# A change to a kernel

A Trainium2 kernel in raw Bass. Each change is traced through the code before it is run; then its result is given, and at the end why.

## The inputs

From the reference program:

~~~python
kernel_name = 'mk_adj_preln_d4_adj_r2_5a9217'
~~~

The reference program's inputs, by name, type and shape:

~~~text
x: float32 [2048, 128]
adj: float32 [2048, 2048]
L0_gnn_weight: float32 [128, 128]
L0_gnn_att_weight: float32 [4, 64]
L2_gnn_W: float32 [3, 128, 128]
L3_gnn_W: float32 [128, 128]
L3_gnn_a: float32 [1, 256]
~~~

## The kernel

This version passes the check below. Parts that the changes do not touch are left out, as marked.

~~~python
import concourse.bass as bass
from concourse import mybir
from contextlib import ExitStack
F32 = mybir.dt.float32
F32R = mybir.dt.float32r
BF16 = mybir.dt.bfloat16
ALU = mybir.AluOpType
ACT = mybir.ActivationFunctionType
AX_X = mybir.AxisListType.X
P = 128
N = 2048
T = N // P
D = 128
H = 4
F = D // H
F1 = F + 1
HALF = N // 2
HT = T // 2
BANK = 512
PW = 3 * D + 2
PC = 3 * D + 1
EPS = 1e-5
TINY = 1.2e-38
KB = 1024
LOW = 1.25
def gnn_stack(nc, x, adj, w0, att0, w2, w3, a3, out):
    ctx = ExitStack()
    with ctx:
        def at(name, kb, shape, dt=F32):
            return nc.alloc_sbuf_tensor_at(name, shape, dt, offset=int((kb + LOW) * KB))
        def sem(name):
            return ctx.enter_context(nc.semaphore(name))
        A = at("A", 0, [P, T, N], BF16)
        ATr = at("ATr", 0, [P, T, HALF], F32R)
        AT = at("AT", 64, [P, T, N], BF16)
        X = at("X", 128, [P, T, D])
        WH = at("WH", 136, [P, T, H, F1])
        B = 144.5
# ... lines 39 to 45 left out
        whc = [at(f"whc_{e}", B + 2.25 * e, [P, T, F1]) for e in range(2)]
        oT = [at(f"oT_{e}", B + 5 + 4 * e, [F1, HALF]) for e in range(2)]
        pmB = at("pmB", B + 13, [P, N])
        p2B = at("p2B", B + 21, [P, N])
        ub = [at(f"ub_{b}", B + 29 + 4 * b, [P, HALF]) for b in range(2)]
        vb = [at(f"vb_{b}", B + 37 + 4 * b, [P, HALF]) for b in range(2)]
        pb = [at(f"pb_{b}", B + 45 + 4 * b, [P, HALF]) for b in range(2)]
        diag = [at(f"diag_{b}", B + 53 + 2 * b, [P, BANK]) for b in range(2)]
        O = at("O", B + 57, [P, T, H, F1])
        Os = at("Os", B + 29, [P, T, H, F1])
# ... lines 56 to 73 left out
        XW = at("XW", 204, [P, T, D])
# ... lines 75 to 80 left out
        def const(name, shape, dt=F32):
            size = 1
            for n in shape[1:]:
                size *= n
            size = -(-size * (2 if dt == BF16 else 4) // 32) * 32
            t = nc.alloc_sbuf_tensor_at(name, shape, dt, offset=int(top[0]))
            top[0] += size
            return t
        ident = const("ident", [P, P])
        identb = const("identb", [P, P], BF16)
        ones = const("ones", [P, P])
        zeros = const("zeros", [P, P], BF16)
        W3 = const("W3", [P, D])
# ... lines 94 to 100 left out
        pcol = const("pcol", [P, T, H])
        ccol = const("ccol", [P, T, H])
        cmax = const("cmax", [P, T, H])
        mcol = const("mcol", [P, T, H])
        tcol = const("tcol", [P, T, H])
        cmin = const("cmin", [P, H])
        pmcol = const("pmcol", [P, H, T])
        p2col = const("p2col", [P, H, T])
        c2col = const("c2col", [P, H, T])
        c1col = const("c1col", [P, H, T])
        cc = [const(f"cc_{e}", [P, T]) for e in range(2)]
        cc2 = [const(f"cc2_{e}", [P, T]) for e in range(2)]
        wsum = const("wsum", [P, H, F1])
# ... lines 114 to 119 left out
        bank = [ctx.enter_context(nc.psum_tensor(f"bank{i}", [P, BANK], F32)) for i in range(8)]
# ... lines 121 to 125 left out
        const_ready = sem("const_ready")
# ... lines 127 to 137 left out
        wsum_ready = sem("wsum_ready")
        logits_ready = sem("logits_ready")
        diag_ready = sem("diag_ready")
        bc_bank = sem("bc_bank")
        bc_copied = sem("bc_copied")
        at_bank = sem("at_bank")
        at_copied = sem("at_copied")
        guard_ready = sem("guard_ready")
        cur_ready = sem("cur_ready")
        uv_ready = sem("uv_ready")
        uv_free = sem("uv_free")
        p_ready = sem("p_ready")
        p_free = sem("p_free")
        oT_ready = sem("oT_ready")
        o_turned = sem("o_turned")
        o_kept = sem("o_kept")
# ... lines 154 to 162 left out
        num_bank = sem("num_bank")
        num_free = sem("num_free")
        dT_ready = sem("dT_ready")
        rec_ready = sem("rec_ready")
        att_ready = sem("att_ready")
        att_free = sem("att_free")
# ... lines 169 to 172 left out
        pmax = sem("pmax")
# ... lines 174 to 180 left out
        CREDIT = {uv_free: 2, p_free: 2, oT_ready: 4, o_turned: 2, o_kept: 2, at_copied: 4, mm_copied: 2,
                  num_bank: 4, num_free: 4, att_ready: 2, att_free: 2}
        def apart(engine):
            engine.sem_inc(passed, 1)
        def steps(engine, lead, follow, turn=None):
# ... lines 186 to 203 left out
            def load(it, b):
                sp.dma_start(a32[b][:, :], adj[bass.ds(it * P, P), :]).then_inc(a_loaded[b], 16)
# ... lines 206 to 215 left out
        def _(pool):
            for free, count in CREDIT.items():
                pool.sem_inc(free, count)
            nc.gpsimd.memset(ones[:, :], 1.0).then_inc(const_ready, 1)
            nc.gpsimd.memset(zeros[:, :], 0.0).then_inc(const_ready, 1)
            nc.gpsimd.memset(power[:, :], -0.5).then_inc(const_ready, 1)
            nc.gpsimd.memset(WH[:, :, :, F:F1], 1.0).then_inc(const_ready, 1)
            pool.wait_ge(const_ready, 4)
            nc.gpsimd.affine_select(out=ident[:, :], in_=ones[:, :], compare_op=ALU.is_equal, fill=0.0, base=0,
                                    pattern=[[-1, P]], channel_multiplier=1).then_inc(const_ready, 1)
            pool.wait_ge(const_ready, 5)
            nc.gpsimd.tensor_copy(identb[:, :], ident[:, :]).then_inc(const_ready, 1)
            def rstd_of(layer):
                pool.wait_ge(var_ready, layer + 1)
                nc.gpsimd.tensor_tensor(rstd[:, :], var[:, :], power[:, :], ALU.pow).then_inc(rstd_ready, 1)
            def diagonal(dst, col, n):
                if not isinstance(n, int) or n >= 2:
                    pool.wait_ge(bc_bank, n - 1)
                if not isinstance(n, int):
                    apart(pool)
                nc.gpsimd.tensor_tensor(dst[:, :].rearrange("p (t q) -> p t q", q=P),
                                        ident[:, :].unsqueeze(1).to_broadcast([P, 4, P]),
                                        col.unsqueeze(2).to_broadcast([P, 4, P]), ALU.mult).then_inc(diag_ready, 1)
            rstd_of(0)
            pool.wait_ge(logits_ready, 1)
            for n in range(16):
                diagonal(diag[n % 2], c1col[:, n // 4, 4 * (n % 4):4 * (n % 4) + 4], n)
            pool.wait_ge(guard_ready, 1)
            pool.wait_ge(bc_copied, 16)
            with pool.Fori(0, 2) as g:
                for e in range(2):
                    h = 2 * g + e
                    pool.wait_ge(oT_ready, 4 * g + 2 * e + 2)
                    nc.gpsimd.tensor_copy(whc[e][:, :, :], WH[:, :, bass.ds(h, 1), :].rearrange("p t o f -> p t (o f)")).then_inc(cur_ready, 1)
                    nc.gpsimd.tensor_copy(cc[e][:, :], c1col[:, bass.ds(h, 1), :].rearrange("p o t -> p (o t)")).then_inc(cur_ready, 1)
                    nc.gpsimd.tensor_copy(cc2[e][:, :], c2col[:, bass.ds(h, 1), :].rearrange("p o t -> p (o t)")).then_inc(cur_ready, 1)
                    for half in range(2):
                        for k in range(4):
                            col = (pmcol, p2col)[k // 2]
                            t0 = HT * half + 4 * (k % 2)
                            diagonal(diag[k % 2], col[:, bass.ds(h, 1), t0:t0 + 4].rearrange("p o t -> p (o t)"),
                                     16 + 16 * g + 8 * e + 4 * half + k)
            rstd_of(1)
            rstd_of(2)
            rstd_of(3)
            pool.wait_ge(logits_ready, 2)
            n0 = 48
            for k in range(8):
                diagonal(diag3[k % 2], (c3, r3)[k // 4][:, 4 * (k % 4):4 * (k % 4) + 4], n0 + k)
            pool.wait_ge(bc_bank, n0 + 8)
            pool.wait_ge(bc_copied, n0 + 8)
            def z_step(jt, s=None):
                for q in range(2):
# ... lines 269 to 294 left out
        def _(act):
# ... lines 296 to 302 left out
            def turn_h(dst, use):
                for q in range(4):
                    act.wait_ge(hT_banks, 4 * use + q + 1)
                    nc.scalar.copy(dst[:, q * BANK:(q + 1) * BANK], bank[q][:, :]).then_inc(hT_ready, 1)
            turn_h(hT0, 0)
            for n in range(16):
                act.wait_ge(bc_bank, n + 1)
                nc.scalar.copy(cB[n // 4][:, (n % 4) * BANK:(n % 4 + 1) * BANK], bank[4 + n % 2][:, :]).then_inc(bc_copied, 1)
            with act.Fori(0, HT) as g:
                for b in range(2):
                    act.wait_ge(a_loaded[b], 16 * g + 16)
                    nc.scalar.copy(A[:, bass.ds(2 * g + b, 1), :].rearrange("p o n -> p (o n)"), a32[b][:, :]).then_inc(a_ready, 1)
            with act.Fori(0, 2) as g:
                for e in range(2):
                    for half in range(2):
                        u = 4 * g + 2 * e + half
                        for k in range(4):
                            n = 16 + 4 * u + k
                            lo = HALF * half + BANK * (k % 2)
                            act.wait_ge(bc_bank, n + 1)
                            nc.scalar.copy((pmB, p2B)[k // 2][:, lo:lo + BANK], bank[4 + k % 2][:, :]).then_inc(bc_copied, 1)
                        act.wait_ge(bc_copied, 16 + 4 * u + 4)
                        act.wait_ge(cur_ready, 6 * g + 3 * e + 3)
                        hs = slice(HALF * half, HALF * half + HALF)
                        for jt in range(T):
                            act.wait_ge(uv_free, T * u + jt + 1)
                            nc.scalar.activation(ub[jt % 2][:, :], pmB[:, hs], ACT.Exp, bias=cc[e][:, jt:jt + 1]).then_inc(uv_ready, 1)
                            nc.scalar.activation(vb[jt % 2][:, :], p2B[:, hs], ACT.Exp, bias=cc2[e][:, jt:jt + 1]).then_inc(uv_ready, 1)
                        act.wait_ge(p_free, T * u + T + 2)
                        act.wait_ge(o_turned, u + 1)
                        nc.scalar.copy(oT[half][:, 0:BANK], bank[2 * half][0:F1, :])
                        nc.scalar.copy(oT[half][:, BANK:HALF], bank[2 * half + 1][0:F1, :]).then_inc(oT_ready, 1)
            def products(dst, base):
                with act.Fori(0, HT) as g:
                    for b in range(2):
                        act.wait_ge(mm_bank, base + 2 * g + b + 1)
                        nc.scalar.copy(dst[:, bass.ds(2 * g + b, 1), :].rearrange("p o n -> p (o n)"),
                                       bank[b][:, 0:PC]).then_inc(mm_copied, 1)
# ... lines 341 to 382 left out
        def _(pe):
            def turn_h(src, layer, use):
                pe.wait_ge(h_ready, layer + 1)
                for t in range(T):
                    last = nc.tensor.transpose(bank[t // 4][:, P * (t % 4):P * (t % 4) + P], src[:, t, :], ident[:, :])
                    if t % 4 == 3:
                        last.then_inc(hT_banks, 1)
            def broadcast(dg, n, b):
                pe.wait_ge(diag_ready, n + 1)
                if not isinstance(n, int) or n >= 2:
                    pe.wait_ge(bc_copied, n - 1)
                nc.tensor.matmul(bank[4 + b][:, :], ones[:, :], dg[b][:, :], start=True, stop=True).then_inc(bc_bank, 1)
            pe.wait_ge(const_ready, 6)
            turn_h(h0, 0, 0)
# ... lines 397 to 415 left out
            with pe.Fori(0, HT) as g:
                for b in range(2):
                    it = 2 * g + b
                    pe.wait_ge(a_ready, it + 1)
                    for grp in range(2):
                        pe.wait_ge(at_copied, 2 * it + grp + 1)
                        for k in range(8):
                            jt = 8 * grp + k
# ... lines 424 to 427 left out
            pe.wait_ge(at_copied, 2 * T + 4)
            pe.wait_ge(wsum_ready, 1)
            with pe.Fori(0, 2) as g:
                for e in range(2):
                    for half in range(2):
                        u = 4 * g + 2 * e + half
                        for k in range(4):
                            broadcast(diag, 16 + 4 * u + k, k % 2)
                        pe.wait_ge(cur_ready, 6 * g + 3 * e + 3)
                        pe.wait_ge(oT_ready, u + 3)
                        for jt in range(T):
                            pe.wait_ge(p_ready, T * u + jt + 1)
                            for c in range(2):
                                last = nc.tensor.matmul(bank[2 * half + c][0:F1, :], whc[e][:, jt, :],
                                                        pb[jt % 2][:, BANK * c:BANK * c + BANK],
                                                        start=jt == 0, stop=jt == T - 1)
                            last.then_inc(p_free, 1)
                        pe.wait_ge(oT_ready, u + 5)
                        pe.wait_ge(o_kept, u + 1)
                        for t in range(HT):
                            last = nc.tensor.matmul(bank[6 + half][:, F1 * t:F1 * t + F1], oT[half][:, P * t:P * t + P],
                                                    ident[0:F1, 0:F1], start=True, stop=True)
                        last.then_inc(o_turned, 1)
            def product(adjacency, pieces, number):
                pe.wait_ge(pieces_ready, number + 1)
                base = T * number
                with pe.Fori(0, HT) as g:
                    for b in range(2):
                        i = 2 * g + b
                        pe.wait_ge(mm_copied, base + i + 1)
                        for kt in range(T):
                            last = nc.tensor.matmul(bank[b][:, 0:PC], adjacency[:, kt, bass.ds(i * P, P)],
                                                    pieces[:, kt, 0:PC], start=kt == 0, stop=kt == T - 1)
                        last.then_inc(mm_bank, 1)
# ... lines 462 to 520 left out
        def _(dve):
            done = [0]
            def then(instruction):
                done[0] += 1
                instruction.then_inc(vec, 1)
                dve.wait_ge(vec, done[0])
# ... lines 527 to 544 left out
            def split(src, dst, rest):
                then(nc.vector.tensor_copy(dst[:, :, 0:D], src))
                then(nc.vector.tensor_tensor(rest[:, :, :], src, dst[:, :, 0:D], ALU.subtract))
                then(nc.vector.tensor_copy(dst[:, :, D:2 * D], rest[:, :, :]))
                nc.vector.tensor_tensor(dst[:, :, 2 * D:3 * D], rest[:, :, :], dst[:, :, D:2 * D],
                                        ALU.subtract).then_inc(pieces_ready, 1)
# ... lines 551 to 569 left out
            nc.vector.tensor_scalar(c2col[:, :, :], c1col[:, :, :], 0.2, None, ALU.mult).then_inc(logits_ready, 1)
            dve.wait_ge(wsum_bank, 1)
            nc.vector.tensor_copy(wsum[:, :, :].rearrange("p h f -> p (h f)"), bank[7][:, 0:H * F1]).then_inc(wsum_ready, 1)
            for h in range(H):
                dve.wait_ge(bc_copied, 4 * h + 4)
                then(nc.vector.tensor_reduce(cmin[:, h:h + 1], cB[h][:, :], AX_X, ALU.min))
                then(nc.vector.tensor_scalar(cmin[:, h:h + 1], cmin[:, h:h + 1], 1.0, None, ALU.subtract))
                then(nc.vector.tensor_scalar(cB[h][:, :], cB[h][:, :], cmin[:, h:h + 1], None, ALU.subtract))
            for it in range(T):
                for grp in range(2):
                    dve.wait_ge(at_bank, 2 * it + grp + 1)
                    nc.vector.tensor_copy(AT[:, 8 * grp:8 * grp + 8, P * it:P * it + P],
                                          bankb[2 * (it % 2) + grp][:, :].rearrange("p (j i) -> p j i", j=8)
                                          ).then_inc(at_copied, 1)
                for h in range(H):
                    last = nc.vector.tensor_tensor_reduce(out=junk[:, :], in0=A[:, it, :], in1=cB[h][:, :], scale=1.0,
# ... lines 586 to 596 left out
            nc.vector.tensor_tensor(p2col[:, :, :].rearrange("p h t -> p t h"), tcol[:, :, :], mcol[:, :, :],
                                    ALU.subtract).then_inc(guard_ready, 1)
            dve.wait_ge(at_copied, 2 * T + 4)
            with dve.Fori(0, 2) as g:
                for e in range(2):
                    for half in range(2):
                        u = 4 * g + 2 * e + half
                        for jt in range(T):
                            n = T * u + jt
                            b = jt % 2
                            dve.wait_ge(uv_ready, 2 * n + 2)
                            nc.vector.tensor_tensor(ub[b][:, :], ub[b][:, :], vb[b][:, :], ALU.max).then_inc(pmax, 1)
                            dve.wait_ge(pmax, n + 1)
                            dve.wait_ge(p_free, n + 1)
                            nc.vector.tensor_tensor(pb[b][:, :], ub[b][:, :], AT[:, jt, HALF * half:HALF * half + HALF],
                                                    ALU.min).then_inc(p_ready, 1)
                            dve.wait_ge(p_ready, n + 1)
                            dve.sem_inc(uv_free, 1)
                        dve.wait_ge(o_turned, u + 3)
                        nc.vector.tensor_copy(O[:, HT * half:HT * half + HT, bass.ds(2 * g + e, 1), :].rearrange("p t o f -> p t (o f)"),
                                              bank[6 + half][:, 0:HT * F1].rearrange("p (t f) -> p t f", f=F1)
                                              ).then_inc(o_kept, 1)
            dve.wait_ge(o_kept, 8 + 2)
            Ow, Osw = (t[:, :, :, :].rearrange("p t h f -> p t (h f)") for t in (O, Os))
            then(nc.vector.tensor_scalar(tcol[:, :, :].unsqueeze(3), O[:, :, :, F:F1], 0.0, None, ALU.is_equal))
            then(nc.vector.tensor_tensor(Os[:, :, :, :], tcol[:, :, :].unsqueeze(3).to_broadcast([P, T, H, F1]),
                                         wsum[:, :, :].unsqueeze(1).to_broadcast([P, T, H, F1]), ALU.mult))
            then(nc.vector.tensor_tensor(Ow, Ow, Osw, ALU.add))
            then(nc.vector.reciprocal(tcol[:, :, :].unsqueeze(3), O[:, :, :, F:F1]))
            then(nc.vector.tensor_tensor(O[:, :, :, 0:F], O[:, :, :, 0:F],
                                         tcol[:, :, :].unsqueeze(3).to_broadcast([P, T, H, F]), ALU.mult))
            X4 = X[:, :, :].rearrange("p t (h f) -> p t h f", h=H)
            then(nc.vector.tensor_tensor(X4, X4, O[:, :, :, 0:F], ALU.add))
# ... lines 630 to 684 left out
            def second_half():
                dve.wait_ge(num_bank, 2 * T + 4)
                narrow(1, range(T))
# ... lines 688 to 694 left out
_INS = ["x", "adj", "L0_gnn_weight", "L0_gnn_att_weight", "L2_gnn_W", "L3_gnn_W", "L3_gnn_a"]
def kernel(**inputs):
# ... lines 697 to 702 left out
    for name in _INS:
        a = np.ascontiguousarray(inputs[name])
        arrays[f"in_{name}"] = a
        args.append(nc.dram_tensor(f"in_{name}", a.shape, mb.dt.from_np(a.dtype), kind="ExternalInput").ap())
    args.append(nc.dram_tensor("out_0", (N, D), mb.dt.float32, kind="ExternalOutput").ap())
# ... lines 708 to 711 left out
~~~

## The check

Each version is built for the chip and then run in the instruction-level simulator with its race detector on. The run must end, and the outputs must be finite and agree with the reference within bounds. A version can fail by a data race, a semaphore race, a deadlock, NaN or inf, wrong values, a read of memory that it has not written, or a refusal by the build. The simulator fills memory that was never written with NaN and refuses most reads of bytes that still belong to an earlier tile.

## Change 1, to the kernel above

~~~diff
--- before.py
+++ after.py
@@ -3,6 +3,7 @@
 from contextlib import ExitStack
 F32 = mybir.dt.float32
 F32R = mybir.dt.float32r
+I32 = mybir.dt.int32
 BF16 = mybir.dt.bfloat16
 ALU = mybir.AluOpType
 ACT = mybir.ActivationFunctionType
@@ -19,6 +20,9 @@
 BANK = 512
 PW = 3 * D + 2
 PC = 3 * D + 1
+WC = H * F1 + H
+CHUNKS = ((0, 5), (5, 10), (10, 16))
+NC = len(CHUNKS)
 EPS = 1e-5
 TINY = 1.2e-38
 KB = 1024
@@ -34,7 +38,8 @@
         ATr = at("ATr", 0, [P, T, HALF], F32R)
         AT = at("AT", 64, [P, T, N], BF16)
         X = at("X", 128, [P, T, D])
-        WH = at("WH", 136, [P, T, H, F1])
+        WX = at("WX", 136, [P, T, WC])
+        WH = WX[:, :, 0:H * F1].rearrange("p t (h f) -> p t h f", f=F1)
         B = 144.5
         a32 = [at(f"a32_{b}", B + 8 * b, [P, N]) for b in range(2)]
         cB = [at(f"cB_{h}", B + 16 + 8 * h, [P, N]) for h in range(H)]
@@ -52,6 +57,21 @@
         pb = [at(f"pb_{b}", B + 45 + 4 * b, [P, HALF]) for b in range(2)]
         diag = [at(f"diag_{b}", B + 53 + 2 * b, [P, BANK]) for b in range(2)]
         O = at("O", B + 57, [P, T, H, F1])
+        Oc = at("Oc", 136, [P, T, H, F1])
+        slots = at("slots", B + 16, [P, T, T])
+        slotb = at("slotb", B + 42, [P, T, T], BF16)
+        G = [at(f"G_{b}", B + 4 * b, [P, T, P], BF16) for b in range(2)]
+        zc = [at(f"zc_{b}", B + 8 + 6 * b, [P, NC, H, P]) for b in range(2)]
+        pc = [at(f"pc_{b}", B + 20 + 6 * b, [P, NC, H, P]) for b in range(2)]
+        wc = [at(f"wc_{b}", B + 32 + 1.75 * b, [P, NC, WC]) for b in range(2)]
+        ATc = [at(f"ATc_{b}", B + 35.5 + 0.75 * b, [P, NC, P], BF16) for b in range(2)]
+        mB = [at(f"mB_{b}", B + 37 + 2 * b, [P, H * P]) for b in range(2)]
+        rows = [at(f"rows_{b}", B + 44 + 4 * b, [P, 2, H, P]) for b in range(2)]
+        rest0 = at("rest0", B + 52, [P, 4, WC])
+        tri = at("tri", B + 54.25, [P, P], BF16)
+        iota = at("iota", B + 54.5, [P, P], BF16)
+        some = at("some", B + 54.75, [P, T, T], BF16)
+        whp = at("whp", B + 55.25, [P, T, 3, WC], BF16)
         Os = at("Os", B + 29, [P, T, H, F1])
         acc = at("acc", B + 15, [P, T, PC])
         pcs = at("pcs", B + 39.5, [P, T, PW], BF16)
@@ -90,6 +110,9 @@
         identb = const("identb", [P, P], BF16)
         ones = const("ones", [P, P])
         zeros = const("zeros", [P, P], BF16)
+        onesb = const("onesb", [P, P], BF16)
+        over = const("over", [P, 1])
+        dense = const("dense", [P, 1], I32)
         W3 = const("W3", [P, D])
         a3B = const("a3B", [P, 2, D])
         W2 = const("W2", [P, 3, D])
@@ -142,6 +165,28 @@
         bc_copied = sem("bc_copied")
         at_bank = sem("at_bank")
         at_copied = sem("at_copied")
+        pieces0_ready = sem("pieces0_ready")
+        edge_bank = sem("edge_bank")
+        some_ready = sem("some_ready")
+        rank_bank = sem("rank_bank")
+        iota_ready = sem("iota_ready")
+        over_ready = sem("over_ready")
+        over_bank = sem("over_bank")
+        choice = sem("choice")
+        g_ready = sem("g_ready")
+        gathered = sem("gathered")
+        w_copied = sem("w_copied")
+        e_copied = sem("e_copied")
+        rows_ready = sem("rows_ready")
+        rows_bank = sem("rows_bank")
+        m_copied = sem("m_copied")
+        zc_ready = sem("zc_ready")
+        zc_leaky = sem("zc_leaky")
+        zc_less = sem("zc_less")
+        zc_exp = sem("zc_exp")
+        pc_ready = sem("pc_ready")
+        pc_used = sem("pc_used")
+        oc_copied = sem("oc_copied")
         guard_ready = sem("guard_ready")
         cur_ready = sem("cur_ready")
         uv_ready = sem("uv_ready")
@@ -179,9 +224,30 @@
         passed = sem("passed")
         stored = sem("stored")
         CREDIT = {uv_free: 2, p_free: 2, oT_ready: 4, o_turned: 2, o_kept: 2, at_copied: 4, mm_copied: 2,
-                  num_bank: 4, num_free: 4, att_ready: 2, att_free: 2}
+                  some_ready: 2, gathered: 2, w_copied: 2, e_copied: 2, rows_bank: 4, zc_less: 2, pc_ready: 2,
+                  pc_used: 2, oc_copied: 2, num_bank: 4, num_free: 4, att_ready: 2, att_free: 2}
         def apart(engine):
             engine.sem_inc(passed, 1)
+        def choose(engine, by_slots, over_all):
+            engine.wait_ge(choice, 2)
+            flag = engine.alloc_register("dense_" + str(engine.engine).split(".")[-1])
+            engine.reg_load(flag, dense[0:1, 0:1])
+            with engine.If_ne(flag, 0):
+                over_all()
+            with engine.Else():
+                by_slots()
+        def rounds(engine, lead, follow):
+            lead(0, 0)
+            for it in range(2):
+                lead(it + 1, (it + 1) % 2)
+                follow(it, it % 2)
+            with engine.Fori(1, HT - 1) as g:
+                for b in range(2):
+                    lead(2 * g + b + 1, (b + 1) % 2)
+                    follow(2 * g + b, b)
+            lead(T - 1, 1)
+            follow(T - 2, 0)
+            follow(T - 1, 1)
         def steps(engine, lead, follow, turn=None):
             lead(0, 0, 0)
             for half in range(2):
@@ -220,10 +286,11 @@
             nc.gpsimd.memset(zeros[:, :], 0.0).then_inc(const_ready, 1)
             nc.gpsimd.memset(power[:, :], -0.5).then_inc(const_ready, 1)
             nc.gpsimd.memset(WH[:, :, :, F:F1], 1.0).then_inc(const_ready, 1)
-            pool.wait_ge(const_ready, 4)
+            nc.gpsimd.memset(onesb[:, :], 1.0).then_inc(const_ready, 1)
+            pool.wait_ge(const_ready, 5)
             nc.gpsimd.affine_select(out=ident[:, :], in_=ones[:, :], compare_op=ALU.is_equal, fill=0.0, base=0,
                                     pattern=[[-1, P]], channel_multiplier=1).then_inc(const_ready, 1)
-            pool.wait_ge(const_ready, 5)
+            pool.wait_ge(const_ready, 6)
             nc.gpsimd.tensor_copy(identb[:, :], ident[:, :]).then_inc(const_ready, 1)
             def rstd_of(layer):
                 pool.wait_ge(var_ready, layer + 1)
@@ -240,21 +307,60 @@
             pool.wait_ge(logits_ready, 1)
             for n in range(16):
                 diagonal(diag[n % 2], c1col[:, n // 4, 4 * (n % 4):4 * (n % 4) + 4], n)
-            pool.wait_ge(guard_ready, 1)
-            pool.wait_ge(bc_copied, 16)
-            with pool.Fori(0, 2) as g:
-                for e in range(2):
-                    h = 2 * g + e
-                    pool.wait_ge(oT_ready, 4 * g + 2 * e + 2)
-                    nc.gpsimd.tensor_copy(whc[e][:, :, :], WH[:, :, bass.ds(h, 1), :].rearrange("p t o f -> p t (o f)")).then_inc(cur_ready, 1)
-                    nc.gpsimd.tensor_copy(cc[e][:, :], c1col[:, bass.ds(h, 1), :].rearrange("p o t -> p (o t)")).then_inc(cur_ready, 1)
-                    nc.gpsimd.tensor_copy(cc2[e][:, :], c2col[:, bass.ds(h, 1), :].rearrange("p o t -> p (o t)")).then_inc(cur_ready, 1)
-                    for half in range(2):
-                        for k in range(4):
-                            col = (pmcol, p2col)[k // 2]
-                            t0 = HT * half + 4 * (k % 2)
-                            diagonal(diag[k % 2], col[:, bass.ds(h, 1), t0:t0 + 4].rearrange("p o t -> p (o t)"),
-                                     16 + 16 * g + 8 * e + 4 * half + k)
+            pool.wait_ge(bc_bank, 16)
+            nc.gpsimd.affine_select(out=tri[:, :], in_=onesb[:, :], compare_op=ALU.is_ge, fill=0.0, base=0,
+                                    pattern=[[1, P]], channel_multiplier=-1).then_inc(pieces0_ready, 1)
+            count = 1
+            for q in range(4):
+                ts = slice(4 * q, 4 * q + 4)
+                for k, (dst, x0, x1) in enumerate((
+                        (whp[:, ts, 0, :], WX[:, ts, :], None),
+                        (rest0[:, :, :], WX[:, ts, :], whp[:, ts, 0, :]),
+                        (whp[:, ts, 1, :], rest0[:, :, :], None),
+                        (whp[:, ts, 2, :], rest0[:, :, :], whp[:, ts, 1, :]))):
+                    if x1 is None:
+                        step = nc.gpsimd.tensor_copy(dst, x0)
+                    else:
+                        step = nc.gpsimd.tensor_tensor(dst, x0, x1, ALU.subtract)
+                    step.then_inc(pieces0_ready, 1)
+                    count += 1
+                    pool.wait_ge(pieces0_ready, count)
+            def over_all():
+                pool.wait_ge(guard_ready, 1)
+                pool.wait_ge(bc_copied, 16)
+                with pool.Fori(0, 2) as g:
+                    for e in range(2):
+                        h = 2 * g + e
+                        pool.wait_ge(oT_ready, 4 * g + 2 * e + 2)
+                        nc.gpsimd.tensor_copy(whc[e][:, :, :], WH[:, :, bass.ds(h, 1), :].rearrange("p t o f -> p t (o f)")).then_inc(cur_ready, 1)
+                        nc.gpsimd.tensor_copy(cc[e][:, :], c1col[:, bass.ds(h, 1), :].rearrange("p o t -> p (o t)")).then_inc(cur_ready, 1)
+                        nc.gpsimd.tensor_copy(cc2[e][:, :], c2col[:, bass.ds(h, 1), :].rearrange("p o t -> p (o t)")).then_inc(cur_ready, 1)
+                        for half in range(2):
+                            for k in range(4):
+                                col = (pmcol, p2col)[k // 2]
+                                t0 = HT * half + 4 * (k % 2)
+                                diagonal(diag[k % 2], col[:, bass.ds(h, 1), t0:t0 + 4].rearrange("p o t -> p (o t)"),
+                                         16 + 16 * g + 8 * e + 4 * half + k)
+                pool.wait_ge(bc_bank, 48)
+            def row_diagonals(it, b):
+                for k, col in enumerate((pcol, mcol)):
+                    pool.wait_ge(rows_bank, 2 * it + k + 1)
+                    if not isinstance(it, int):
+                        apart(pool)
+                    nc.gpsimd.tensor_tensor(rows[b][:, k, :, :],
+                                            ident[:, :].unsqueeze(1).to_broadcast([P, H, P]),
+                                            col[:, bass.ds(it, 1), :].rearrange("p o h -> p (o h)").unsqueeze(2)
+                                            .to_broadcast([P, H, P]), ALU.mult).then_inc(rows_ready, 1)
+            def less_m(it, b):
+                pool.wait_ge(m_copied, it + 1)
+                pool.wait_ge(zc_leaky, it + 1)
+                z = zc[b][:, :, :, :].rearrange("p c h i -> p c (h i)")
+                nc.gpsimd.tensor_tensor(z, z, mB[b][:, :].unsqueeze(1).to_broadcast([P, NC, H * P]),
+                                        ALU.subtract).then_inc(zc_less, 1)
+            def by_slots():
+                rounds(pool, row_diagonals, less_m)
+                pool.sem_inc(diag_ready, 32)
+            choose(pool, by_slots, over_all)
             rstd_of(1)
             rstd_of(2)
             rstd_of(3)
@@ -312,26 +418,60 @@
                 for b in range(2):
                     act.wait_ge(a_loaded[b], 16 * g + 16)
                     nc.scalar.copy(A[:, bass.ds(2 * g + b, 1), :].rearrange("p o n -> p (o n)"), a32[b][:, :]).then_inc(a_ready, 1)
-            with act.Fori(0, 2) as g:
-                for e in range(2):
-                    for half in range(2):
-                        u = 4 * g + 2 * e + half
-                        for k in range(4):
-                            n = 16 + 4 * u + k
-                            lo = HALF * half + BANK * (k % 2)
-                            act.wait_ge(bc_bank, n + 1)
-                            nc.scalar.copy((pmB, p2B)[k // 2][:, lo:lo + BANK], bank[4 + k % 2][:, :]).then_inc(bc_copied, 1)
-                        act.wait_ge(bc_copied, 16 + 4 * u + 4)
-                        act.wait_ge(cur_ready, 6 * g + 3 * e + 3)
-                        hs = slice(HALF * half, HALF * half + HALF)
-                        for jt in range(T):
-                            act.wait_ge(uv_free, T * u + jt + 1)
-                            nc.scalar.activation(ub[jt % 2][:, :], pmB[:, hs], ACT.Exp, bias=cc[e][:, jt:jt + 1]).then_inc(uv_ready, 1)
-                            nc.scalar.activation(vb[jt % 2][:, :], p2B[:, hs], ACT.Exp, bias=cc2[e][:, jt:jt + 1]).then_inc(uv_ready, 1)
-                        act.wait_ge(p_free, T * u + T + 2)
-                        act.wait_ge(o_turned, u + 1)
-                        nc.scalar.copy(oT[half][:, 0:BANK], bank[2 * half][0:F1, :])
-                        nc.scalar.copy(oT[half][:, BANK:HALF], bank[2 * half + 1][0:F1, :]).then_inc(oT_ready, 1)
+            def over_all():
+                with act.Fori(0, 2) as g:
+                    for e in range(2):
+                        for half in range(2):
+                            u = 4 * g + 2 * e + half
+                            for k in range(4):
+                                n = 16 + 4 * u + k
+                                lo = HALF * half + BANK * (k % 2)
+                                act.wait_ge(bc_bank, n + 1)
+                                nc.scalar.copy((pmB, p2B)[k // 2][:, lo:lo + BANK], bank[4 + k % 2][:, :]).then_inc(bc_copied, 1)
+                            act.wait_ge(bc_copied, 16 + 4 * u + 4)
+                            act.wait_ge(cur_ready, 6 * g + 3 * e + 3)
+                            hs = slice(HALF * half, HALF * half + HALF)
+                            for jt in range(T):
+                                act.wait_ge(uv_free, T * u + jt + 1)
+                                nc.scalar.activation(ub[jt % 2][:, :], pmB[:, hs], ACT.Exp, bias=cc[e][:, jt:jt + 1]).then_inc(uv_ready, 1)
+                                nc.scalar.activation(vb[jt % 2][:, :], p2B[:, hs], ACT.Exp, bias=cc2[e][:, jt:jt + 1]).then_inc(uv_ready, 1)
+                            act.wait_ge(p_free, T * u + T + 2)
+                            act.wait_ge(o_turned, u + 1)
+                            nc.scalar.copy(oT[half][:, 0:BANK], bank[2 * half][0:F1, :])
+                            nc.scalar.copy(oT[half][:, BANK:HALF], bank[2 * half + 1][0:F1, :]).then_inc(oT_ready, 1)
+            def slot_logits(it, b):
+                act.wait_ge(gathered, it + 3)
+                act.wait_ge(pc_used, it + 1)
+                nc.scalar.copy(wc[b][:, :, :].rearrange("p c w -> p (c w)"), bank[b][:, 0:NC * WC]).then_inc(w_copied, 1)
+                act.wait_ge(rows_bank, 2 * it + 6)
+                act.wait_ge(zc_less, it + 1)
+                nc.scalar.copy(mB[b][:, :], bank[5][:, :]).then_inc(m_copied, 1)
+                act.wait_ge(w_copied, it + 3)
+                act.wait_ge(pc_ready, it + 1)
+                for c in range(NC):
+                    for h in range(H):
+                        last = nc.scalar.activation(zc[b][:, c, h, :], bank[4][:, P * h:P * h + P], ACT.Identity,
+                                                    bias=wc[b][:, c, H * F1 + h:H * F1 + h + 1])
+                last.then_inc(zc_ready, 1)
+            def copy_output(it):
+                act.wait_ge(pc_used, it + 3)
+                if not isinstance(it, int):
+                    apart(act)
+                nc.scalar.copy(Oc[:, bass.ds(it, 1), :, :].rearrange("p o h f -> p (o h f)"),
+                               bank[6 + it % 2 if isinstance(it, int) else 6 + parity[0]][:, 0:H * F1]).then_inc(oc_copied, 1)
+            parity = [0]
+            def slot_exp(it, b):
+                act.wait_ge(zc_less, it + 3)
+                z = zc[b][:, :, :, :].rearrange("p c h i -> p (c h i)")
+                nc.scalar.activation(z, z, ACT.Exp).then_inc(zc_exp, 1)
+                if not isinstance(it, int) or it > 0:
+                    parity[0] = 1 - b
+                    copy_output(it - 1)
+            def by_slots():
+                rounds(act, slot_logits, slot_exp)
+                copy_output(T - 1)
+                act.sem_inc(bc_copied, 32)
+            choose(act, by_slots, over_all)
             def products(dst, base):
                 with act.Fori(0, HT) as g:
                     for b in range(2):
@@ -392,7 +532,7 @@
                 if not isinstance(n, int) or n >= 2:
                     pe.wait_ge(bc_copied, n - 1)
                 nc.tensor.matmul(bank[4 + b][:, :], ones[:, :], dg[b][:, :], start=True, stop=True).then_inc(bc_bank, 1)
-            pe.wait_ge(const_ready, 6)
+            pe.wait_ge(const_ready, 7)
             turn_h(h0, 0, 0)
             pe.wait_ge(w_loaded, 80)
             for k in range(3):
@@ -425,29 +565,86 @@
                                 bankb[2 * b + grp][:, P * k:P * k + P],
                                 A[:, bass.ds(it, 1), P * jt:P * jt + P].rearrange("p o n -> p (o n)"), identb[:, :])
                         last.then_inc(at_bank, 1)
+                    pe.wait_ge(some_ready, it + 1)
+                    for jt in range(T):
+                        last = nc.tensor.matmul(bank[6][:, T * b + jt:T * b + jt + 1],
+                                                A[:, bass.ds(it, 1), P * jt:P * jt + P].rearrange("p o n -> p (o n)"),
+                                                onesb[:, 0:1], start=True, stop=True)
+                    last.then_inc(edge_bank, 1)
+            pe.wait_ge(pieces0_ready, 1)
+            nc.tensor.matmul(bank[7][:, 256:256 + P], onesb[:, :], tri[:, :], start=True, stop=True).then_inc(rank_bank, 1)
+            pe.wait_ge(some_ready, T + 2)
+            pe.wait_ge(bc_copied, 16)
+            someF = some[:, :, :].rearrange("p i j -> p (i j)")
+            ranks = bank[4][:, 0:T * T].rearrange("p (i j) -> p i j", j=T)
+            nc.tensor.matmul(bank[4][:, 0:T * T], tri[:, :], someF, start=True, stop=False)
+            for first, end in CHUNKS:
+                for jt in range(first, end - 1):
+                    nc.tensor.matmul(ranks[:, :, jt + 1:end], onesb[:, :],
+                                     some[:, :, jt:jt + 1].to_broadcast([P, T, end - 1 - jt]), start=False, stop=False)
+            nc.tensor.matmul(bank[4][:, 0:T * T], zeros[:, :], someF, start=False, stop=True).then_inc(rank_bank, 1)
+            pe.wait_ge(over_ready, 1)
+            nc.tensor.matmul(bank[5][:, 0:1], ones[:, :], over[:, :], start=True, stop=True).then_inc(over_bank, 1)
             pe.wait_ge(at_copied, 2 * T + 4)
             pe.wait_ge(wsum_ready, 1)
-            with pe.Fori(0, 2) as g:
-                for e in range(2):
-                    for half in range(2):
-                        u = 4 * g + 2 * e + half
-                        for k in range(4):
-                            broadcast(diag, 16 + 4 * u + k, k % 2)
-                        pe.wait_ge(cur_ready, 6 * g + 3 * e + 3)
-                        pe.wait_ge(oT_ready, u + 3)
-                        for jt in range(T):
-                            pe.wait_ge(p_ready, T * u + jt + 1)
-                            for c in range(2):
-                                last = nc.tensor.matmul(bank[2 * half + c][0:F1, :], whc[e][:, jt, :],
-                                                        pb[jt % 2][:, BANK * c:BANK * c + BANK],
-                                                        start=jt == 0, stop=jt == T - 1)
-                            last.then_inc(p_free, 1)
-                        pe.wait_ge(oT_ready, u + 5)
-                        pe.wait_ge(o_kept, u + 1)
-                        for t in range(HT):
-                            last = nc.tensor.matmul(bank[6 + half][:, F1 * t:F1 * t + F1], oT[half][:, P * t:P * t + P],
-                                                    ident[0:F1, 0:F1], start=True, stop=True)
-                        last.then_inc(o_turned, 1)
+            def over_all():
+                with pe.Fori(0, 2) as g:
+                    for e in range(2):
+                        for half in range(2):
+                            u = 4 * g + 2 * e + half
+                            for k in range(4):
+                                broadcast(diag, 16 + 4 * u + k, k % 2)
+                            pe.wait_ge(cur_ready, 6 * g + 3 * e + 3)
+                            pe.wait_ge(oT_ready, u + 3)
+                            for jt in range(T):
+                                pe.wait_ge(p_ready, T * u + jt + 1)
+                                for c in range(2):
+                                    last = nc.tensor.matmul(bank[2 * half + c][0:F1, :], whc[e][:, jt, :],
+                                                            pb[jt % 2][:, BANK * c:BANK * c + BANK],
+                                                            start=jt == 0, stop=jt == T - 1)
+                                last.then_inc(p_free, 1)
+                            pe.wait_ge(oT_ready, u + 5)
+                            pe.wait_ge(o_kept, u + 1)
+                            for t in range(HT):
+                                last = nc.tensor.matmul(bank[6 + half][:, F1 * t:F1 * t + F1], oT[half][:, P * t:P * t + P],
+                                                        ident[0:F1, 0:F1], start=True, stop=True)
+                            last.then_inc(o_turned, 1)
+            def gather(it, b):
+                pe.wait_ge(g_ready, it + 1)
+                pe.wait_ge(w_copied, it + 1)
+                pe.wait_ge(e_copied, it + 1)
+                for c, (first, end) in enumerate(CHUNKS):
+                    for jt in range(first, end):
+                        for k in range(3):
+                            nc.tensor.matmul(bank[b][:, WC * c:WC * c + WC], G[b][:, jt, :], whp[:, jt, k, :],
+                                             start=jt == first and k == 0, stop=jt == end - 1 and k == 2)
+                        last = nc.tensor.matmul(bank[2 + b][:, P * c:P * c + P], G[b][:, jt, :],
+                                                AT[:, jt, bass.ds(it * P, P)], start=jt == first, stop=jt == end - 1)
+                last.then_inc(gathered, 1)
+            def gather_and_rows(it, b):
+                if not isinstance(it, int) or it < T - 1:
+                    gather(it + 1, 1 - b)
+                for k, free in enumerate((zc_ready, m_copied)):
+                    pe.wait_ge(rows_ready, 2 * it + k + 1)
+                    if not isinstance(it, int) or it > 0:
+                        pe.wait_ge(free, it)
+                    nc.tensor.matmul(bank[4 + k][:, :], ones[:, :], rows[b][:, k, :, :].rearrange("p h i -> p (h i)"),
+                                     start=True, stop=True).then_inc(rows_bank, 1)
+            def slot_output(it, b):
+                pe.wait_ge(pc_ready, it + 3)
+                pe.wait_ge(w_copied, it + 3)
+                pe.wait_ge(oc_copied, it + 1)
+                for h in range(H):
+                    for c in range(NC):
+                        last = nc.tensor.matmul(bank[6 + b][:, F1 * h:F1 * h + F1], pc[b][:, c, h, :],
+                                                wc[b][:, c, F1 * h:F1 * h + F1], start=c == 0, stop=c == NC - 1)
+                last.then_inc(pc_used, 1)
+            def by_slots():
+                pe.wait_ge(pieces0_ready, 17)
+                gather(0, 0)
+                rounds(pe, gather_and_rows, slot_output)
+                pe.sem_inc(bc_bank, 32)
+            choose(pe, by_slots, over_all)
             def product(adjacency, pieces, number):
                 pe.wait_ge(pieces_ready, number + 1)
                 base = T * number
@@ -567,6 +764,7 @@
                                              attB[:, :, F * k:F * k + F].unsqueeze(1).to_broadcast([P, T, H, F]), ALU.mult))
                 then(nc.vector.tensor_reduce(col[:, :, :], pr, AX_X, ALU.add))
             then(nc.vector.tensor_copy(c1col[:, :, :].rearrange("p h t -> p t h"), ccol[:, :, :]))
+            then(nc.vector.tensor_copy(WX[:, :, H * F1:WC], ccol[:, :, :]))
             nc.vector.tensor_scalar(c2col[:, :, :], c1col[:, :, :], 0.2, None, ALU.mult).then_inc(logits_ready, 1)
             dve.wait_ge(wsum_bank, 1)
             nc.vector.tensor_copy(wsum[:, :, :].rearrange("p h f -> p (h f)"), bank[7][:, 0:H * F1]).then_inc(wsum_ready, 1)
@@ -581,6 +779,9 @@
                     nc.vector.tensor_copy(AT[:, 8 * grp:8 * grp + 8, P * it:P * it + P],
                                           bankb[2 * (it % 2) + grp][:, :].rearrange("p (j i) -> p j i", j=8)
                                           ).then_inc(at_copied, 1)
+                dve.wait_ge(edge_bank, it + 1)
+                nc.vector.tensor_scalar(some[:, it, :], bank[6][:, T * (it % 2):T * (it % 2) + T], 0.0, None,
+                                        ALU.is_gt).then_inc(some_ready, 1)
                 for h in range(H):
                     last = nc.vector.tensor_tensor_reduce(out=junk[:, :], in0=A[:, it, :], in1=cB[h][:, :], scale=1.0,
                                                           scalar=0.0, op0=ALU.mult, op1=ALU.max,
@@ -596,37 +797,87 @@
             then(nc.vector.tensor_scalar(tcol[:, :, :], pcol[:, :, :], 0.2, None, ALU.mult))
             nc.vector.tensor_tensor(p2col[:, :, :].rearrange("p h t -> p t h"), tcol[:, :, :], mcol[:, :, :],
                                     ALU.subtract).then_inc(guard_ready, 1)
-            dve.wait_ge(at_copied, 2 * T + 4)
-            with dve.Fori(0, 2) as g:
-                for e in range(2):
-                    for half in range(2):
-                        u = 4 * g + 2 * e + half
-                        for jt in range(T):
-                            n = T * u + jt
-                            b = jt % 2
-                            dve.wait_ge(uv_ready, 2 * n + 2)
-                            nc.vector.tensor_tensor(ub[b][:, :], ub[b][:, :], vb[b][:, :], ALU.max).then_inc(pmax, 1)
-                            dve.wait_ge(pmax, n + 1)
-                            dve.wait_ge(p_free, n + 1)
-                            nc.vector.tensor_tensor(pb[b][:, :], ub[b][:, :], AT[:, jt, HALF * half:HALF * half + HALF],
-                                                    ALU.min).then_inc(p_ready, 1)
-                            dve.wait_ge(p_ready, n + 1)
-                            dve.sem_inc(uv_free, 1)
-                        dve.wait_ge(o_turned, u + 3)
-                        nc.vector.tensor_copy(O[:, HT * half:HT * half + HT, bass.ds(2 * g + e, 1), :].rearrange("p t o f -> p t (o f)"),
-                                              bank[6 + half][:, 0:HT * F1].rearrange("p (t f) -> p t f", f=F1)
-                                              ).then_inc(o_kept, 1)
-            dve.wait_ge(o_kept, 8 + 2)
-            Ow, Osw = (t[:, :, :, :].rearrange("p t h f -> p t (h f)") for t in (O, Os))
-            then(nc.vector.tensor_scalar(tcol[:, :, :].unsqueeze(3), O[:, :, :, F:F1], 0.0, None, ALU.is_equal))
-            then(nc.vector.tensor_tensor(Os[:, :, :, :], tcol[:, :, :].unsqueeze(3).to_broadcast([P, T, H, F1]),
-                                         wsum[:, :, :].unsqueeze(1).to_broadcast([P, T, H, F1]), ALU.mult))
-            then(nc.vector.tensor_tensor(Ow, Ow, Osw, ALU.add))
-            then(nc.vector.reciprocal(tcol[:, :, :].unsqueeze(3), O[:, :, :, F:F1]))
-            then(nc.vector.tensor_tensor(O[:, :, :, 0:F], O[:, :, :, 0:F],
-                                         tcol[:, :, :].unsqueeze(3).to_broadcast([P, T, H, F]), ALU.mult))
-            X4 = X[:, :, :].rearrange("p t (h f) -> p t h f", h=H)
-            then(nc.vector.tensor_tensor(X4, X4, O[:, :, :, 0:F], ALU.add))
+            dve.wait_ge(rank_bank, 1)
+            nc.vector.tensor_copy(iota[:, :], bank[7][:, 256:256 + P]).then_inc(iota_ready, 1)
+            dve.wait_ge(iota_ready, 1)
+            dve.wait_ge(rank_bank, 2)
+            then(nc.vector.tensor_tensor(slots[:, :, :], bank[4][:, 0:T * T].rearrange("p (i j) -> p i j", j=T),
+                                         some[:, :, :], ALU.mult))
+            then(nc.vector.tensor_reduce(over[:, :], slots[:, :, :].rearrange("p i j -> p (i j)"), AX_X, ALU.max))
+            then(nc.vector.tensor_scalar(over[:, :], over[:, :], float(P), None, ALU.is_gt))
+            dve.sem_inc(over_ready, 1)
+            nc.vector.tensor_copy(slotb[:, :, :], slots[:, :, :]).then_inc(choice, 1)
+            dve.wait_ge(over_bank, 1)
+            nc.vector.tensor_scalar(dense[:, :], bank[5][:, 0:1], 0.0, None, ALU.is_gt).then_inc(choice, 1)
+            def finish(o):
+                Ow, Osw = (t[:, :, :, :].rearrange("p t h f -> p t (h f)") for t in (o, Os))
+                then(nc.vector.tensor_scalar(tcol[:, :, :].unsqueeze(3), o[:, :, :, F:F1], 0.0, None, ALU.is_equal))
+                then(nc.vector.tensor_tensor(Os[:, :, :, :], tcol[:, :, :].unsqueeze(3).to_broadcast([P, T, H, F1]),
+                                             wsum[:, :, :].unsqueeze(1).to_broadcast([P, T, H, F1]), ALU.mult))
+                then(nc.vector.tensor_tensor(Ow, Ow, Osw, ALU.add))
+                then(nc.vector.reciprocal(tcol[:, :, :].unsqueeze(3), o[:, :, :, F:F1]))
+                then(nc.vector.tensor_tensor(o[:, :, :, 0:F], o[:, :, :, 0:F],
+                                             tcol[:, :, :].unsqueeze(3).to_broadcast([P, T, H, F]), ALU.mult))
+                X4 = X[:, :, :].rearrange("p t (h f) -> p t h f", h=H)
+                then(nc.vector.tensor_tensor(X4, X4, o[:, :, :, 0:F], ALU.add))
+            def over_all():
+                dve.wait_ge(at_copied, 2 * T + 4)
+                with dve.Fori(0, 2) as g:
+                    for e in range(2):
+                        for half in range(2):
+                            u = 4 * g + 2 * e + half
+                            for jt in range(T):
+                                n = T * u + jt
+                                b = jt % 2
+                                dve.wait_ge(uv_ready, 2 * n + 2)
+                                nc.vector.tensor_tensor(ub[b][:, :], ub[b][:, :], vb[b][:, :], ALU.max).then_inc(pmax, 1)
+                                dve.wait_ge(pmax, n + 1)
+                                dve.wait_ge(p_free, n + 1)
+                                nc.vector.tensor_tensor(pb[b][:, :], ub[b][:, :], AT[:, jt, HALF * half:HALF * half + HALF],
+                                                        ALU.min).then_inc(p_ready, 1)
+                                dve.wait_ge(p_ready, n + 1)
+                                dve.sem_inc(uv_free, 1)
+                            dve.wait_ge(o_turned, u + 3)
+                            nc.vector.tensor_copy(O[:, HT * half:HT * half + HT, bass.ds(2 * g + e, 1), :].rearrange("p t o f -> p t (o f)"),
+                                                  bank[6 + half][:, 0:HT * F1].rearrange("p (t f) -> p t f", f=F1)
+                                                  ).then_inc(o_kept, 1)
+                dve.wait_ge(o_kept, 8 + 2)
+                finish(O)
+            def one_hot(it, b):
+                dve.wait_ge(gathered, it + 1)
+                if not isinstance(it, int):
+                    apart(dve)
+                nc.vector.tensor_tensor(G[b][:, :, :], iota[:, :].unsqueeze(1).to_broadcast([P, T, P]),
+                                        slotb[:, bass.ds(it, 1), :].rearrange("p o j -> p (o j)").unsqueeze(2)
+                                        .to_broadcast([P, T, P]), ALU.is_equal).then_inc(g_ready, 1)
+            def edges_and_leaky(it, b):
+                if not isinstance(it, int) or it < T - 1:
+                    one_hot(it + 1, 1 - b)
+                dve.wait_ge(gathered, it + 3)
+                nc.vector.tensor_copy(ATc[b][:, :, :].rearrange("p c i -> p (c i)"),
+                                      bank[2 + b][:, 0:NC * P]).then_inc(e_copied, 1)
+                dve.wait_ge(zc_ready, it + 1)
+                z = zc[b][:, :, :, :].rearrange("p c h i -> p (c h i)")
+                nc.vector.scalar_tensor_tensor(z, z, 0.2, z, ALU.mult, ALU.max).then_inc(zc_leaky, 1)
+            def mask(it, b):
+                dve.wait_ge(zc_exp, it + 1)
+                dve.wait_ge(e_copied, it + 3)
+                dve.wait_ge(pc_used, it + 1)
+                nc.vector.tensor_tensor(pc[b][:, :, :, :], zc[b][:, :, :, :],
+                                        ATc[b][:, :, :].unsqueeze(2).to_broadcast([P, NC, H, P]),
+                                        ALU.min).then_inc(pc_ready, 1)
+            def by_slots():
+                one_hot(0, 0)
+                rounds(dve, edges_and_leaky, mask)
+                dve.wait_ge(oc_copied, T + 2)
+                finish(Oc)
+            before = done[0]
+            def counted(part):
+                def run():
+                    done[0] = before
+                    part()
+                return run
+            choose(dve, counted(by_slots), counted(over_all))
             layernorm(1, h1)
             then(nc.vector.memset(pcs[:, :, 3 * D:PW], 1.0))
             split(h1[:, :, :], pcs, s1)
~~~

### Trace

1. Hunks in order.
   - Names: `I32`, `WC` = 136, `CHUNKS`, `NC` = 3.
   - SBUF: `WH` becomes a view of `WX`. New buffers are `Oc`, `slots`, `slotb`, `G`, `zc`, `pc`, `wc`, `ATc`, `mB`, `rows`, `rest0`, `tri`, `iota`, `some`, `whp`. New constants are `onesb`, `over`, `dense`.
   - 22 semaphores, new credits (`some_ready: 2` among them), `choose`, `rounds`.
   - Pool: `onesb`, shifted `const_ready` counts, `tri`, `whp` pieces, two branches.
   - Act: slot logits, exp and output copy, as a branch.
   - PE: `const_ready` 7, edge counts into bank 6, `iota` into bank 7, ranks into bank 4, `over` into bank 5, two branches.
   - DVE: `WX` logit columns, `some`, slots, `dense`, `finish`, two branches.

2. Space. `WX` is 16·136·4 = 8704 B, 136 to 144.5, meeting `B` exactly. From `B`: `G` 0–8, `zc` 8–20, `pc` 20–32, `wc` 32–35.5 (1632 B in each 1792), `ATc` 35.5–37, `mB` 37–41, `slotb` 42–42.5, `rows` 44–52, `rest0` 52–54.125, `tri` 54.25, `iota` 54.5, `some` 54.75–55.25, `whp` 55.25–68 (13056 B). `whp` ends at 212.5 against `XW` ending at 212. The start of `top` and the place of `junk` are left out, so neither overlap can be settled.

3. Do reused bytes have live readers? `slots` lies under `zc[1]`, but every engine that runs a branch waits `choice` 2, and the first of those increments is the copy that reads `slots`. `tri` lies in `diag_0` (53–55). Pool waits `bc_bank` 16, so PE has read all the diagonals. `some` crosses both diag buffers, and DVE has waited `bc_copied` 16 first. `Oc` lies on `WX`; PE gathers only after `pieces0_ready` 17, when Pool has read all of `WX`. These reuses are ordered.

4. Constants: four old memsets plus `onesb` give 5, ident 6, identb 7, and PE waits 7. In `whp`, `count` starts at 1 for `tri` and 16 steps reach 17. Each step waits for the last, so `rest0` is not overwritten early.

5. Ranks: `tri[p,q]` is 1 for q ≥ p, so `tri.T @ some` is an inclusive prefix, and `onesb.T @ tri` gives 1..128. Chunk (0,5) adds tile jt to columns jt+1..4. The bank 4 group opens over all 256 columns with `start=True`, so later adds accumulate. A slot above 128 sets `over`; up to 128, bf16 is exact. The values are sound.

6. The edge counts in the PE loop. PE runs `pe.wait_ge(some_ready, it + 1)`, then sixteen matmuls into `bank[6][:, T * b + jt:T * b + jt + 1]`. DVE reads `bank[6][:, T * (it % 2):T * (it % 2) + T]` after `edge_bank` it+1 and increments `some_ready`, which starts at 2. Does anything keep PE off bank 6 while DVE reads it?
   - it=0: wait 1 holds by credit. PE writes columns 0–15, and `edge_bank` = 1.
   - it=1: the `at_copied` waits are 3 and 4, met by credit 4; `some_ready` 2 is met by credit. PE writes columns 16–31 of bank 6 while DVE may be reading columns 0–15.
   - it=2: `at_copied` 5 and 6 need only DVE's copies of it=0, and `some_ready` 3 needs only the read of it=0. PE writes columns 0–15 while the read of it=1 may be running.
   - it=15: `some_ready` 16 means 14 real increments, its 0..13; the read of it=14 can be open. `at_copied` 32 means 28 copies, up to it=13.
   `a_ready` comes from Act and holds PE only by loads and casts.

7. Do the disjoint columns excuse it? The Trainium skill's PSUM page says a TensorE write and a VectorE read in one bank and quadrant at once raise a collision even on disjoint columns, and that guards belong on bank × quadrant. Both accesses span all 128 partitions of bank 6, the same 2 KiB bank. The credit of 2 protects bytes, not the bank. The transposes differ: `bankb[2 * b + grp]` spreads four slots over four banks. This is an unordered bank conflict.

8. Later bank uses. The iota matmul writes bank 7 after DVE's `wsum` copy, since the PE loop's `at_copied` waits come from later DVE work. Ranks in bank 4 wait `bc_copied` 16; bank 5 is read before `choice` 2. In the rounds, `bank[b]` waits `w_copied`, `bank[2 + b]` waits `e_copied`, bank 4 waits `zc_ready`, bank 5 `m_copied`, and `bank[6 + b]` `oc_copied`. Each parity has its own bank or a full wait.

9. Rounds for deadlock: leads run 0, 1, 2, then g=1 gives 3 and 4, g=6 gives 13 and 14, then 15; follows cover 0..15. Act's lead(2) needs `pc_used` 3, which is `slot_output(0)`; PE does that after lead(1), once DVE's `mask(0)` has run. That needs Act's `slot_exp(0)`, which precedes lead(2). PE's `slot_output(2)` needs `oc_copied` 3, from `copy_output(0)` in `slot_exp(1)`. The parity there is 1−b = 0, bank 6, as written. No cycle appears.

10. After the branch, `bc_bank`, `bc_copied` and `diag_ready` each gain 32 to reach 48, which the n0 = 48 diagonals expect. `counted` restores `done[0]`, and both branches run the same `finish`, so `vec` agrees. `finish(Oc)` waits `oc_copied` 18 = 16 + 2, covering all copies before `Os` overwrites `pc`, `wc` and `mB`.

11. Operands: edge matmuls are bf16 on both sides; `dense` is int32 in SBUF, read after `choice` 2; Pool touches only SBUF. No operand is plainly illegal.

12. Weighing: steps 6 and 7 leave PE's bank 6 write and DVE's bank 6 read unordered from it=1 on, before either branch. The rest closes, apart from the unseen placements of `junk` and `top`. The forecast is a data race by PSUM bank conflict; the doubt is whether the detector treats disjoint columns of one bank as a conflict.

Verdict before the run: it fails with a data race (chance of passing: 40 in 100).

### Result

The version failed with a data race.

~~~text
PsumBankConflict: PSUM bank conflict (core 0): PE WRITE(bank6) and the earlier DVE READ(bank6) both use PSUM bank 6, partitions 0-31, and nothing orders them: the earlier instruction is DVE instruction #79 and engine PE is only synchronized with DVE instructions through #63.
Prior Instruction I-5649 : DVE TensorScalarPtr wait:S[edge_bank]>=1 out=[dt.bfloat16@some_100_set:[[256, 128], [1, 16]]] in=[dt.float32@bank6_set:[[512, 128], [1, 16]], 0] op0=AluOpType.is_gt reverse0=False op1=AluOpType.bypass reverse1=False apply_transpose=False is_tensor_scalar_addr=False is_scalar_tensor_tensor=False is_tensor_tensor_scan=False negate_second_output=False  update:S[some_ready]++1
Current Instruction I-2413 :  PE Matmult wait:S[some_ready]>=R[PE_tmp_2289] out=[dt.float32@bank6_set+16:[[512, 128], [1, 1]]] in=[dt.bfloat16@onesb_139_set:[[128, 128], [1, 1]], dt.bfloat16@A_49_set:R[PE_tmp_2301][[32768, 128], [1, 128]]] start_tensor_calc=True stop_tensor_calc=True tile_size=(128, 128) tile_position=(0, 0) 
~~~

## Trying a fix

Steps 6 and 7 found this. PE's write at `bank6_set+16` is it=1, b=1; DVE instruction #79 reads columns 0-15 and makes `some_ready` 3. PE's wait of `it + 1` asks only 2, the credit. It must ask `it + 2`.

~~~diff
--- before.py
+++ after.py
@@ -566,5 +566,5 @@
                                 A[:, bass.ds(it, 1), P * jt:P * jt + P].rearrange("p o n -> p (o n)"), identb[:, :])
                         last.then_inc(at_bank, 1)
-                    pe.wait_ge(some_ready, it + 1)
+                    pe.wait_ge(some_ready, it + 2)
                     for jt in range(T):
                         last = nc.tensor.matmul(bank[6][:, T * b + jt:T * b + jt + 1],
~~~

Credit 2 plus the `it` earlier reads makes `it + 2`, so every write into bank 6 follows the previous read; it=0 still passes on credit. DVE's read needs only `edge_bank` from the previous iteration, so no cycle forms, and the final wait of `T + 2` stays right. The later bank handovers recount correctly. The remaining risk is a fault hidden behind this one, above all an overlap with the unprinted `junk`, `top` or layer-norm buffers. Chance of passing: 77 in 100.

The patched version failed with a data race.

~~~text
RaceCondition: Single-core race (core 0)
WRITE(ATc_0_91) without proper synchronization with prior op READ(ATc_0_91) which is DVE instruction #273, but this WRITE is only synchronized with DVE instructions through #270.
Prior Instruction I-6830 : DVE TensorTensor wait:S[pc_used]>=1 out=[dt.float32@pc_0_87_set:[[1536, 128], [1, 1536]]] in=[dt.float32@zc_0_85_set:[[1536, 128], [1, 1536]], dt.bfloat16@ATc_0_91_set:[[384, 128], [128, 3], [0, 4], [1, 128]]] op=AluOpType.min  update:S[pc_ready]++1
Current Instruction I-6834 : DVE TensorCopy wait:S[gathered]>=5 out=[dt.bfloat16@ATc_0_91_set:[[384, 128], [1, 384]]] in=[dt.float32@bank2_set:[[512, 128], [1, 384]]]  update:S[e_copied]++1
~~~

### A second try, on top of the first

The first try's fault is gone: the bank 6 message no longer appears, and another fault that it hid now shows. In `rounds`, DVE runs `follow(0, 0)`, which is `mask(0)`, before `lead(2, 0)`, which is `edges_and_leaky(2, 0)`. The prior instruction #273 is that mask, reading `ATc_0`; the current one waits `gathered` 5, so it=2, and overwrites `ATc_0`. The write is synchronized only through #270, since `gathered` 5 comes from PE's `gather(2)`, which PE issues before `slot_output(0)` waits on `pc_ready`. Program order on DVE gives no completion. With credit 2, `mask(it - 2)` brings `pc_ready` to `it + 1`, and the copy has to wait for that. Act's reuse of `wc` and `zc`, Pool's of `rows` and DVE's of `G` and `pc` are already ordered through the other engines.

~~~diff
--- before.py
+++ after.py
@@ -855,4 +855,5 @@
                     one_hot(it + 1, 1 - b)
                 dve.wait_ge(gathered, it + 3)
+                dve.wait_ge(pc_ready, it + 1)
                 nc.vector.tensor_copy(ATc[b][:, :, :].rearrange("p c i -> p (c i)"),
                                       bank[2 + b][:, 0:NC * P]).then_inc(e_copied, 1)
~~~

`pc_ready` at `it + 1` proves that `mask(it - 2)` has finished reading `ATc[b]`. For it 0 and 1 the credit meets it; later the mask stands earlier in DVE's own stream, so the wait cannot deadlock. Every reuse printed in the rounds then has an ordering wait. What remains is the code after the branch, where left-out buffers and the new regions may overlap, or wrong values from the slot arithmetic. Chance of passing: 76 in 100.

The patched version passed the check.

The passing run bears out both waits together; the patched version was not run on a chip. It orders both pairs, though no run shows that the second wait does more than satisfy the check. The first wait gives up the overlap of PE's next edge counts with DVE's read of bank 6, while the credit of 2 stays useful only for the first trip. For `ATc`, a wait on `pc_ready` at `it + 3` after `mask` would also do. The run took the slots branch, so `over_all` is untested.

## Why change 1 failed

The deciding rule is on the Trainium skill's PSUM page: a TensorE write and a VectorE read of one bank and quadrant at once collide even on disjoint columns, raising `PSUM_COLLISION` and spoiling reads. A chip would be harmed whenever the two overlap in time (not run). Before the change this loop held no edge counts: its transposes went through four banks under the four credits of `at_copied`.

The second fault has a rule of its own. The check does not take the order of two DVE instructions in the stream as proof that the first has finished reading. An overwrite of `ATc[b]` needs an explicit drain, or a wait on a count that the reader raised, or on one that follows from it. The count of `gathered` does not follow from `mask`, whereas PE's `slot_output` does. No run shows whether a chip would be harmed by that second one.

The trace in hindsight. The forecast of the failure was right, decided by steps 6 and 7. The result settles step 12's doubt: the checker does treat disjoint columns of a bank as a conflict. Step 12's "The rest closes" did not hold: no step looked at `ATc[b]` being rewritten by DVE after `mask` reads it, and the second run shows that the check objects. Step 2 rested on left-out placements of `top` and `junk`; it also left open that `whp` (199.75 to 212.5) covers all of `XW` (204 to 212), whose users are not printed. The patched version passed with those placements unchanged, so on these inputs the check finds no fault in them.

To carry over. When a credit lets PE write PSUM for one trip while VectorE may still read another trip's results, check that the two accesses use different banks, or different quadrants of one bank, not merely different columns. When a compute instruction on VectorE rewrites a buffer that an earlier one on that engine last read, look for a wait or an explicit drain that proves the read finished; program order alone does not satisfy the check.
